# First full version of the two-layer graph kernel: split-precision adjacency products, MLP and merge, layernorm, pair-weighted node mixing, second adjacency pass

A Trainium2 kernel in raw Bass, reviewed for correctness before it was run.

## The reference

~~~python
import numpy as np
import jax
import jax.numpy as jnp
def _softmax(x, axis=-1):
    return jax.nn.softmax(x, axis=axis)
def _gelu(x):
    return jax.nn.gelu(x, approximate=True)
def _silu(x):
    return jax.nn.silu(x)
def _sigmoid(x):
    return jax.nn.sigmoid(x)
def _layernorm(x, axis=-1, eps=1e-05):
    m = jnp.mean(x, axis=axis, keepdims=True)
    v = jnp.var(x, axis=axis, keepdims=True)
    return (x - m) / jnp.sqrt(v + eps)
def _scatter_add(tgt, idx, src, axis=0):
    return tgt.at[idx].add(src)
def _segment_sum(src, seg, n):
    return jax.ops.segment_sum(src, seg, n)
kernel_name = 'mk_adj_preln_d2_adj_r2_fa40a3'
def setup_inputs(seed: int=0):
    np.random.seed(seed)
    _w = jnp.asarray
    def _rec_inputs():
        import jax
        import jax.numpy as jnp
        _gk = jax.random.key(seed)
        x = -0.0005207 + 1.001 * jax.random.normal(jax.random.fold_in(_gk, 1), (4096, 128), jnp.float32)
        _a = jax.random.bernoulli(jax.random.fold_in(_gk, 2), 0.000488281, (4096, 4096))
        _a = jnp.logical_or(_a, jnp.eye(4096, dtype=bool))
        _af = _a.astype(jnp.float32)
        _af = _af * jax.random.uniform(jax.random.fold_in(_gk, 3), (4096, 4096), jnp.float32, 0.05, 1)
        adj = _af
        return (x, adj)
    x, adj = _rec_inputs()
    def _L0_gnn_setup():
        import jax, jax.numpy as jnp
        import numpy as np
        N = 4096
        D = 128
        L = 3
        def _cxin_conv(x, a, eps, W, b):
            ax = a @ x
            h = ax + (1.0 + eps[0]) * ax
            for i in range(L):
                h = jax.nn.relu(h @ W[i].T + b[i])
            return h
        key = jax.random.key(seed)
        ks = jax.random.split(key, 8)
        s = 1.0 / np.sqrt(D)
        return {'x1': jax.random.normal(ks[0], (N, D), jnp.float32), 'x2': jax.random.normal(ks[1], (N, D), jnp.float32), 'G1': jax.random.uniform(ks[2], (N, N), jnp.float32), 'G2': jax.random.uniform(ks[3], (N, N), jnp.float32), 'eps1': jnp.zeros((1,), jnp.float32), 'eps2': jnp.zeros((1,), jnp.float32), 'W1': jax.random.normal(ks[4], (L, D, D), jnp.float32) * s, 'b1': jnp.zeros((L, D), jnp.float32), 'W2': jax.random.normal(ks[5], (L, D, D), jnp.float32) * s, 'b2': jnp.zeros((L, D), jnp.float32), 'Wm': jax.random.normal(ks[6], (D, 2 * D), jnp.float32) * (1.0 / np.sqrt(2 * D)), 'bm': jnp.zeros((D,), jnp.float32)}
    _L0_gnn_all = _L0_gnn_setup()
    _L0_gnn_in = {k: v for k, v in _L0_gnn_all.items() if k in ('x2', 'eps1', 'eps2', 'W1', 'b1', 'W2', 'b2', 'Wm', 'bm')}
    del _L0_gnn_all
    def _L1_gnn_setup():
        import jax, jax.numpy as jnp
        import numpy as np
        N = 10000
        D = 128
        F = 128
        K = F // 8
        key = jax.random.key(seed)
        k1, k2, k3, k4, k5 = jax.random.split(key, 5)
        h = jax.random.normal(k1, (N, D), dtype=jnp.float32)
        adj = jax.random.uniform(k2, (N, N), dtype=jnp.float32)
        W1 = jax.random.normal(k3, (D, K), dtype=jnp.float32) * 0.05
        W2 = jax.random.normal(k4, (K, D, F), dtype=jnp.float32) * 0.05
        b = jax.random.normal(k5, (K, F), dtype=jnp.float32) * 0.05
        return {'h': h, 'adj': adj, 'W1': W1, 'W2': W2, 'b': b}
    _L1_gnn_all = _L1_gnn_setup()
    _L1_gnn_in = {k: v for k, v in _L1_gnn_all.items() if k in ('W1', 'W2', 'b')}
    del _L1_gnn_all
    return {'x': x, 'adj': adj, 'L0_gnn_x2': _L0_gnn_in['x2'], 'L0_gnn_eps1': _L0_gnn_in['eps1'], 'L0_gnn_eps2': _L0_gnn_in['eps2'], 'L0_gnn_W1': _L0_gnn_in['W1'], 'L0_gnn_b1': _L0_gnn_in['b1'], 'L0_gnn_W2': _L0_gnn_in['W2'], 'L0_gnn_b2': _L0_gnn_in['b2'], 'L0_gnn_Wm': _L0_gnn_in['Wm'], 'L0_gnn_bm': _L0_gnn_in['bm'], 'L1_gnn_W1': _L1_gnn_in['W1'], 'L1_gnn_W2': _L1_gnn_in['W2'], 'L1_gnn_b': _L1_gnn_in['b']}
def reference(x, adj, L0_gnn_x2, L0_gnn_eps1, L0_gnn_eps2, L0_gnn_W1, L0_gnn_b1, L0_gnn_W2, L0_gnn_b2, L0_gnn_Wm, L0_gnn_bm, L1_gnn_W1, L1_gnn_W2, L1_gnn_b):
    import jax
    import jax.numpy as jnp
    def _L0_gnn_ref(x1, x2, G1, G2, eps1, eps2, W1, b1, W2, b2, Wm, bm):
        import jax, jax.numpy as jnp
        import numpy as np
        N = 4096
        D = 128
        L = 3
        def _cxin_conv(x, a, eps, W, b):
            ax = a @ x
            h = ax + (1.0 + eps[0]) * ax
            for i in range(L):
                h = jax.nn.relu(h @ W[i].T + b[i])
            return h
        out1 = _cxin_conv(x1, G1, eps1, W1, b1)
        out2 = _cxin_conv(x2, G2, eps2, W2, b2)
        merged = jnp.concatenate((out1, out2), axis=1)
        return merged @ Wm.T + bm
    def _L1_gnn_ref(h, adj, W1, W2, b):
        import jax, jax.numpy as jnp
        import numpy as np
        N = 10000
        D = 128
        F = 128
        K = F // 8
        node = h @ W1
        hw = jnp.einsum('nc,kcf->nkf', h, W2)
        x = jnp.einsum('nk,nkf->nf', node, hw)
        x = adj @ x
        x = x + node @ b
        return jax.nn.relu(x)
    h = jnp.maximum(_layernorm(x, axis=-1), 0.0)
    x = x + _L0_gnn_ref(h, L0_gnn_x2, adj, adj, L0_gnn_eps1, L0_gnn_eps2, L0_gnn_W1, L0_gnn_b1, L0_gnn_W2, L0_gnn_b2, L0_gnn_Wm, L0_gnn_bm)
    h = jnp.maximum(_layernorm(x, axis=-1), 0.0)
    x = x + _L1_gnn_ref(h, adj, L1_gnn_W1, L1_gnn_W2, L1_gnn_b)
    return x
_drawn_inputs = setup_inputs
def setup_inputs(seed=0):
    import zlib
    import numpy as np
    out = dict(_drawn_inputs(seed))
    spreads = {'L0_gnn_b1': (0.0, 0.1), 'L0_gnn_b2': (0.0, 0.1), 'L0_gnn_bm': (0.0, 0.1)}
    factors = {}
    for name, (base, spread) in spreads.items():
        noise = np.random.default_rng([zlib.crc32(name.encode()), seed]).standard_normal(out[name].shape)
        drawn = base * np.exp(spread * noise) if base else spread * noise
        out[name] = jnp.asarray(drawn.astype(out[name].dtype))
    for name, factor in factors.items():
        out[name] = (out[name] * factor).astype(out[name].dtype)
    return out
~~~

## The kernel

A first version; none has passed the check yet.

The kernel computes both pre-norm graph layers in one launch on raw engine queues with hand-placed semaphores. The transposed adjacency streams through a four-slot ring. Scalar and Vector split each chunk into float32r high and low parts, and Tensor forms each product from three float32r matmuls. While Tensor works on the next block's adjacency product, the previous block's MLP, merge, layernorm, pair products and weighted sums are slotted between its chunks. The second pass reuses the layer-one operand buffers for the mixed features, then adds the node bias, applies the relu and adds the residual before storing.

~~~python
from contextlib import ExitStack
import concourse.bass as bass
from concourse import mybir
F32 = mybir.dt.float32
F32R = mybir.dt.float32r
ALU = mybir.AluOpType
ACT = mybir.ActivationFunctionType
AX_X = mybir.AxisListType.X
P = 128
D = 128
BLOCK = 512
TILES = BLOCK // P
PER_CHUNK = 2
RING = 4
LAYERS = 3
LN_EPS = 1e-5
LN_STEPS = 11
def two_layer_graph_kernel(nc, x, adj_t, x2, eps1, eps2, mlp1_w, mlp1_b, mlp2_w, mlp2_b, merge_w, merge_b,
                           node_w, node_w_t, pair_w, node_bias, out):
    N = x.shape[0]
    NODE_TILES = N // P
    BLOCKS = N // BLOCK
    CHUNKS = NODE_TILES // PER_CHUNK
    K = node_w.shape[1]
    QK = BLOCK // D
    QUARTERS = K // QK
    AUX = D + K
    PAIRS = BLOCKS // 2
    LAG = 3
    x_tiles = x.rearrange("(t p) d -> p t d", p=P)
    x2_tiles = x2.rearrange("(t p) d -> p t d", p=P)
    out_tiles = out.rearrange("(b t p) d -> b p t d", p=P, t=TILES)
    with ExitStack() as ctx:
        def sb(name, shape, dt=F32):
            return ctx.enter_context(nc.sbuf_tensor(name, shape, dt))
        def sem(name):
            return ctx.enter_context(nc.semaphore(name))
        adj_raw = sb("adj_raw", [P, RING, PER_CHUNK * BLOCK])
        adj_hi = sb("adj_hi", [P, RING, PER_CHUNK * BLOCK], F32R)
        adj_lo = sb("adj_lo", [P, RING, PER_CHUNK * BLOCK], F32R)
        h_hi = sb("h_hi", [P, NODE_TILES, D], F32R)
        h_lo = sb("h_lo", [P, NODE_TILES, D], F32R)
        x2_hi = sb("x2_hi", [P, NODE_TILES, D], F32R)
        x2_lo = sb("x2_lo", [P, NODE_TILES, D], F32R)
        y_hi, y_lo = h_hi, h_lo
        y = sb("y", [P, NODE_TILES, D])
        x_res = sb("x_res", [P, NODE_TILES, D])
        node_b = sb("node_b", [P, NODE_TILES, D])
        pair_hi = sb("pair_hi", [P, K * D], F32R)
        pair_lo = sb("pair_lo", [P, K * D], F32R)
        aux_hi = sb("aux_hi", [P, AUX], F32R)
        aux_lo = sb("aux_lo", [P, AUX], F32R)
        w1_f32 = sb("w1_f32", [P, K])
        w1t_f32 = sb("w1t_f32", [K, D])
        nb_f32 = sb("nb_f32", [K, D])
        mlp_w = sb("mlp_w", [P, 2, LAYERS, D])
        mlp_b = sb("mlp_b", [P, 2, LAYERS])
        mrg_w = sb("mrg_w", [P, 2, D])
        bm_all = sb("bm_all", [P, D])
        scale = sb("scale", [P, 2])
        ident = sb("ident", [P, P])
        ln_eps = sb("ln_eps", [P, 1])
        act = [sb("act1", [P, BLOCK]), sb("act2", [P, BLOCK])]
        cen = sb("cen", [P, TILES, D])
        sq = sb("sq", [P, TILES, D])
        normed = sb("normed", [P, TILES, D])
        h2t_hi = sb("h2t_hi", [P, BLOCK], F32R)
        h2t_lo = sb("h2t_lo", [P, BLOCK], F32R)
        node = sb("node", [P, TILES, K])
        prod = sb("prod", [P, QUARTERS, QK, D])
        psums = sb("psums", [P, QK, D])
        stat = sb("stat", [P, 8, TILES])
        row_sum, mean, sq_sum, var, std, rstd, newton = (stat[:, n, :] for n in range(7))
        out_buf = [sq, normed]
        bank = [ctx.enter_context(nc.psum_tensor(f"bank{n}", [P, BLOCK], F32)) for n in range(8)]
        acc_h, acc_x2 = bank[0], bank[1]
        acc_y = [bank[0], bank[1]]
        mlp_acc = [bank[2], bank[3]]
        pair_acc = bank[4:8]
        merged, turned = bank[4], bank[5]
        out_acc = [bank[6], bank[7]]
        raw_full = [sem(f"raw_full{n}") for n in range(RING)]
        hi_ready = sem("hi_ready")
        lo_ready = sem("lo_ready")
        chunk_used = sem("chunk_used")
        x_in = [sem(f"x_in{n}") for n in range(2)]
        weights_in = sem("weights_in")
        pair_in = sem("pair_in")
        consts = sem("consts")
        ln_step = sem("ln_step")
        ln_sq = sem("ln_sq")
        ln_std = sem("ln_std")
        h_hi_ready = sem("h_hi_ready")
        h_lo_ready = sem("h_lo_ready")
        res_ready = sem("res_ready")
        x2_hi_ready = sem("x2_hi_ready")
        x2_lo_ready = sem("x2_lo_ready")
        scale_ready = sem("scale_ready")
        w1b_acc = sem("w1b_acc")
        aux_hi_ready = sem("aux_hi_ready")
        aux_lo_ready = sem("aux_lo_ready")
        pair_hi_ready = sem("pair_hi_ready")
        pair_lo_ready = sem("pair_lo_ready")
        acc_h_done = sem("acc_h_done")
        act_ready = [sem("act1_ready"), sem("act2_ready")]
        mlp_done = [sem("mlp1_done"), sem("mlp2_done")]
        merge_done = sem("merge_done")
        turn_done = sem("turn_done")
        h2t_hi_ready = sem("h2t_hi_ready")
        h2t_lo_ready = sem("h2t_lo_ready")
        aux_done = sem("aux_done")
        node_ready = sem("node_ready")
        pair_done = sem("pair_done")
        prod_done = sem("prod_done")
        sum_step = sem("sum_step")
        y_hi_ready = sem("y_hi_ready")
        y_lo_ready = sem("y_lo_ready")
        accy_out = sem("accy_out")
        back_done = sem("back_done")
        biased = sem("biased")
        out_ready = sem("out_ready")
        out_stored = [sem(f"out_stored{n}") for n in range(2)]
        SUM_STEPS = QUARTERS + 1
        BANKS = TILES * QUARTERS
        block = ctx.enter_context(nc.Block())
        @block.sync
        def _(sp):
            def load_chunk(blk, source, c, wait):
                if wait:
                    sp.wait_ge(lo_ready, blk * CHUNKS + c - RING + 1)
                sp.dma_start(adj_raw[:, c % RING, :], adj_t[source, c]).then_inc(raw_full[c % RING], 16)
            for c in range(CHUNKS):
                load_chunk(0, 0, c, c >= RING)
            with sp.Fori(0, BLOCKS - 1) as b:
                for c in range(CHUNKS):
                    load_chunk(b + 1, b + 1, c, True)
            with sp.Fori(0, BLOCKS) as b:
                for c in range(CHUNKS):
                    load_chunk(b + BLOCKS, b, c, True)
        @block.gpsimd
        def _(pool):
            nc.gpsimd.memset(ln_eps[:], LN_EPS).then_inc(consts, 1)
            nc.gpsimd.memset(ident[:], 0.0).then_inc(consts, 1)
            pool.wait_ge(consts, 2)
            nc.gpsimd.affine_select(out=ident[:], in_=ident[:], compare_op=ALU.not_equal, fill=1.0, base=0,
                                    pattern=[[-1, P]], channel_multiplier=1).then_inc(consts, 1)
            pool.wait_ge(weights_in, 16 * 11)
            for g in range(BLOCKS):
                t = slice(g * TILES, (g + 1) * TILES)
                pool.wait_ge(x2_hi_ready, g + 1)
                nc.gpsimd.tensor_tensor(x2_lo[:, t, :], y[:, t, :], x2_hi[:, t, :].bitcast(F32),
                                        ALU.subtract).then_inc(x2_lo_ready, 1)
                pool.wait_ge(ln_step, LN_STEPS * g + 4)
                bm = bm_all[:].rearrange("p (o d) -> p o d", o=1).to_broadcast([P, TILES, D])
                nc.gpsimd.tensor_tensor(x_res[:, t, :], x_res[:, t, :], bm, ALU.add).then_inc(res_ready, 1)
            for n in range(QUARTERS):
                cols = slice(n * BLOCK, (n + 1) * BLOCK)
                pool.wait_ge(pair_hi_ready, n + 1)
                done = nc.gpsimd.tensor_tensor(pair_lo[:, cols], prod[:, n, :, :].rearrange("p k f -> p (k f)"),
                                               pair_hi[:, cols].bitcast(F32), ALU.subtract)
                done.then_inc(pair_lo_ready, 1)
            nc.gpsimd.memset(psums[:, 0, 0:1], 0.0).then_inc(sum_step, SUM_STEPS)
            def sum_tile(b, j):
                banks = b * BANKS + j * QUARTERS + 1
                steps = (b * TILES + (j + 1)) * SUM_STEPS
                pool.wait_ge(prod_done, banks + 2)
                pool.wait_ge(sum_step, steps)
                nc.gpsimd.tensor_tensor(psums[:], prod[:, 0], prod[:, 1], ALU.add).then_inc(sum_step, 1)
                for q in range(2, QUARTERS):
                    pool.wait_ge(prod_done, banks + q + 1)
                    pool.wait_ge(sum_step, steps + q - 1)
                    nc.gpsimd.tensor_tensor(psums[:], psums[:], prod[:, q], ALU.add).then_inc(sum_step, 1)
                pool.wait_ge(sum_step, steps + QUARTERS - 1)
                nc.gpsimd.tensor_tensor(psums[:, 0:2], psums[:, 0:2], psums[:, 2:4], ALU.add).then_inc(sum_step, 1)
                pool.wait_ge(sum_step, steps + QUARTERS)
                nc.gpsimd.tensor_tensor(y[:, bass.ds(b * TILES + j, 1), :], psums[:, 0:1], psums[:, 1:2],
                                        ALU.add).then_inc(sum_step, 1)
            with pool.Fori(0, BLOCKS) as b:
                for j in range(TILES):
                    sum_tile(b, j)
            def store(b, parity):
                pool.wait_ge(out_ready, b + 2)
                pool.dma_start(out_tiles[b], out_buf[parity][:]).then_inc(out_stored[parity], 16)
            with pool.Fori(0, PAIRS) as pair:
                for parity in range(2):
                    store(pair * 2 + parity, parity)
            for parity in range(2):
                pool.wait_ge(out_stored[parity], 16 * (PAIRS + 1))
        @block.scalar
        def _(sc):
            for half in range(2):
                t = slice(half * NODE_TILES // 2, (half + 1) * NODE_TILES // 2)
                sc.dma_start(x_res[:, t, :], x_tiles[:, t, :]).then_inc(x_in[0], 16)
                sc.dma_start(y[:, t, :], x2_tiles[:, t, :]).then_inc(x_in[1], 16)
            for br, (w, bias, e) in enumerate(((mlp1_w, mlp1_b, eps1), (mlp2_w, mlp2_b, eps2))):
                sc.dma_start(mlp_w[:, br], w).then_inc(weights_in, 16)
                sc.dma_start(mlp_b[:, br], bias).then_inc(weights_in, 16)
                sc.dma_start(scale[:, br:br + 1], e.rearrange("(o e) -> o e", o=1).to_broadcast([P, 1])).then_inc(weights_in, 16)
            sc.dma_start(mrg_w[:], merge_w).then_inc(weights_in, 16)
            sc.dma_start(bm_all[:], merge_b.rearrange("(o e) -> o e", o=1).to_broadcast([P, D])).then_inc(weights_in, 16)
            sc.dma_start(w1_f32[:], node_w).then_inc(weights_in, 16)
            sc.dma_start(w1t_f32[:], node_w_t).then_inc(weights_in, 16)
            sc.dma_start(nb_f32[:], node_bias).then_inc(weights_in, 16)
            sc.dma_start(prod[:].rearrange("p q k f -> p (q k f)"), pair_w).then_inc(pair_in, 16)
            def adj_hi_part(blk, c, held):
                sc.wait_ge(raw_full[c % RING], (blk * (CHUNKS // RING) + c // RING + 1) * 16)
                if held:
                    sc.wait_ge(chunk_used, blk * CHUNKS + c - RING + 1)
                nc.scalar.activation(adj_hi[:, c % RING, :], adj_raw[:, c % RING, :], ACT.Copy).then_inc(hi_ready, 1)
            def ln_square(g):
                sc.wait_ge(ln_step, g * LN_STEPS + 4)
                nc.scalar.activation(sq[:], cen[:], ACT.Square).then_inc(ln_sq, 1)
            def ln_root(g):
                sc.wait_ge(ln_step, g * LN_STEPS + 6)
                nc.scalar.activation(std, var, ACT.Sqrt).then_inc(ln_std, 1)
            def take_acc(b, br):
                if br == 0:
                    sc.wait_ge(acc_h_done, b + 1)
                else:
                    sc.wait_ge(chunk_used, (b + 1) * CHUNKS)
                nc.scalar.activation(act[br][:], (acc_h, acc_x2)[br][:], ACT.Copy,
                                     scale=scale[:, br:br + 1]).then_inc(act_ready[br], 1)
            def mlp_relu(b, layer):
                for br in range(2):
                    sc.wait_ge(mlp_done[br], b * LAYERS + layer + 1)
                    nc.scalar.activation(act[br][:], mlp_acc[br][:], ACT.Relu,
                                         bias=mlp_b[:, br, layer:layer + 1]).then_inc(act_ready[br], 1)
            def take_turned(b):
                sc.wait_ge(turn_done, b + 1)
                nc.scalar.activation(h2t_hi[:], turned[:], ACT.Copy).then_inc(h2t_hi_ready, 1)
            def take_aux(b):
                for half in range(2):
                    got = mlp_acc[half][:, 0:2 * AUX].rearrange("p (t c) -> p t c", t=2)
                    sc.wait_ge(aux_done, b * 2 + half + 1)
                    nc.scalar.activation(node_b[:, bass.ds(b * TILES + 2 * half, 2), :], got[:, :, 0:D], ACT.Copy)
                    nc.scalar.activation(node[:, 2 * half:2 * half + 2, :], got[:, :, D:AUX],
                                         ACT.Copy).then_inc(node_ready, 1)
            def node_work(b):
                return {LAG - 1: [lambda: take_acc(b, 0), lambda: take_acc(b, 1)],
                        LAG: [lambda: mlp_relu(b, 0)],
                        LAG + 1: [lambda: mlp_relu(b, 1)],
                        LAG + 2: [lambda: mlp_relu(b, 2)],
                        LAG + 4: [lambda: ln_square(b + BLOCKS)],
                        LAG + 5: [lambda: ln_root(b + BLOCKS)],
                        LAG + 7: [lambda: take_turned(b)],
                        LAG + 8: [lambda: take_aux(b)]}
            nc.scalar.wait_ge(consts, 3)
            nc.scalar.activation(std[:, 0:1], ln_eps[:], ACT.Sqrt)
            def first_part(g):
                t = slice(g * TILES, (g + 1) * TILES)
                sc.wait_ge(x_in[1], 16 * 2 if g >= BLOCKS // 2 else 16)
                nc.scalar.activation(x2_hi[:, t, :], y[:, t, :], ACT.Copy).then_inc(x2_hi_ready, 1)
                ln_square(g)
                ln_root(g)
                sc.wait_ge(ln_step, (g + 1) * LN_STEPS)
                nc.scalar.activation(h_hi[:, t, :], normed[:], ACT.Copy).then_inc(h_hi_ready, 1)
            first_part(0)
            for c in range(CHUNKS):
                adj_hi_part(0, c, c >= RING)
                if c % 2 == 1 and c // 2 + 1 < BLOCKS:
                    first_part(c // 2 + 1)
            sc.wait_ge(pair_in, 16)
            for n in range(QUARTERS):
                nc.scalar.activation(pair_hi[:, n * BLOCK:(n + 1) * BLOCK], prod[:, n, :, :].rearrange("p k f -> p (k f)"),
                                     ACT.Copy).then_inc(pair_hi_ready, 1)
            sc.wait_ge(weights_in, 16 * 11)
            nc.scalar.activation(aux_hi[:, D:AUX], w1_f32[:], ACT.Copy).then_inc(aux_hi_ready, 1)
            sc.wait_ge(w1b_acc, 1)
            nc.scalar.activation(aux_hi[:, 0:D], bank[2][:, 0:D], ACT.Copy).then_inc(aux_hi_ready, 1)
            sc.wait_ge(scale_ready, 1)
            with sc.Fori(0, BLOCKS - 1) as b:
                work = node_work(b)
                for c in range(CHUNKS):
                    adj_hi_part(b + 1, c, True)
                    for step in work.get(c, []):
                        step()
            def y_hi_part(g):
                t = slice(g * TILES, (g + 1) * TILES)
                sc.wait_ge(sum_step, (g * TILES + TILES + 1) * SUM_STEPS)
                sc.wait_ge(chunk_used, BLOCKS * CHUNKS)
                nc.scalar.activation(y_hi[:, t, :], y[:, t, :], ACT.Copy).then_inc(y_hi_ready, 1)
            work = node_work(BLOCKS - 1)
            for c in range(CHUNKS):
                adj_hi_part(BLOCKS, c, True)
                if c == LAG - 1:
                    y_hi_part(0)
                for step in work.get(c, []):
                    step()
                if c >= LAG - 1 and c - LAG + 2 < BLOCKS - 1:
                    y_hi_part(c - LAG + 2)
            def take_accy(b, parity):
                sc.wait_ge(chunk_used, (b + BLOCKS + 1) * CHUNKS)
                nc.scalar.activation(act[parity][:], acc_y[parity][:], ACT.Copy).then_inc(accy_out, 1)
            def second_pass_block(b, parity):
                for c in range(CHUNKS):
                    adj_hi_part(b + BLOCKS, c, True)
                    if c == LAG - 1:
                        take_accy(b - 1, 1 - parity)
            y_hi_part(BLOCKS - 1)
            second_pass_block(1, 1)
            with sc.Fori(0, PAIRS - 1) as pair:
                second_pass_block(pair * 2 + 2, 0)
                second_pass_block(pair * 2 + 3, 1)
            take_accy(BLOCKS - 1, 1)
        @block.vector
        def _(ve):
            def adj_lo_part(blk, c, held):
                ve.wait_ge(hi_ready, blk * CHUNKS + c + 1)
                if held:
                    ve.wait_ge(chunk_used, blk * CHUNKS + c - RING + 1)
                nc.vector.tensor_tensor(adj_lo[:, c % RING, :], adj_raw[:, c % RING, :],
                                        adj_hi[:, c % RING, :].bitcast(F32), ALU.subtract).then_inc(lo_ready, 1)
            def over_row(v):
                return v.rearrange("p (t o) -> p t o", o=1).to_broadcast([P, TILES, D])
            def ln_centre(g, rows):
                at = g * LN_STEPS
                ve.wait_ge(ln_step, at + 1)
                nc.vector.tensor_reduce(row_sum, rows, AX_X, ALU.add).then_inc(ln_step, 1)
                ve.wait_ge(ln_step, at + 2)
                nc.vector.tensor_scalar(mean, row_sum, 1.0 / D, None, ALU.mult).then_inc(ln_step, 1)
                ve.wait_ge(ln_step, at + 3)
                nc.vector.tensor_tensor(cen[:], rows, over_row(mean), ALU.subtract).then_inc(ln_step, 1)
            def ln_variance(g):
                at = g * LN_STEPS + 4
                ve.wait_ge(ln_sq, g + 1)
                nc.vector.tensor_reduce(sq_sum, sq[:], AX_X, ALU.add).then_inc(ln_step, 1)
                ve.wait_ge(ln_step, at + 1)
                nc.vector.tensor_scalar(var, sq_sum, 1.0 / D, LN_EPS, ALU.mult, ALU.add).then_inc(ln_step, 1)
            def ln_scale(g):
                at = g * LN_STEPS + 6
                ve.wait_ge(ln_std, g + 1)
                nc.vector.reciprocal(rstd, std).then_inc(ln_step, 1)
                ve.wait_ge(ln_step, at + 1)
                nc.vector.tensor_tensor(newton, rstd, rstd, ALU.mult).then_inc(ln_step, 1)
                ve.wait_ge(ln_step, at + 2)
                nc.vector.scalar_tensor_tensor(newton, newton, -0.5, var, ALU.mult, ALU.mult).then_inc(ln_step, 1)
                ve.wait_ge(ln_step, at + 3)
                nc.vector.scalar_tensor_tensor(rstd, newton, 1.5, rstd, ALU.add, ALU.mult).then_inc(ln_step, 1)
                ve.wait_ge(ln_step, at + 4)
                nc.vector.scalar_tensor_tensor(normed[:], cen[:], 0.0, over_row(rstd), ALU.max,
                                               ALU.mult).then_inc(ln_step, 1)
            def add_residual(b):
                t = bass.ds(b * TILES, TILES)
                ve.wait_ge(merge_done, b + 1)
                nc.vector.tensor_tensor(x_res[:, t, :], merged[:].rearrange("p (t d) -> p t d", t=TILES),
                                        x_res[:, t, :], ALU.add).then_inc(ln_step, 1)
                ln_centre(b + BLOCKS, x_res[:, t, :])
            def h2t_lo_part(b):
                ve.wait_ge(h2t_hi_ready, b + 1)
                nc.vector.tensor_tensor(h2t_lo[:], turned[:], h2t_hi[:].bitcast(F32),
                                        ALU.subtract).then_inc(h2t_lo_ready, 1)
            def weigh(b, n):
                j, q = n // QUARTERS, n % QUARTERS
                ve.wait_ge(pair_done, b * BANKS + n + 1)
                ve.wait_ge(node_ready, b * 2 + j // 2 + 1)
                ve.wait_ge(sum_step, (b * TILES + j) * SUM_STEPS + max(q, 1))
                coef = node[:, j, q * QK:(q + 1) * QK].rearrange("p (k o) -> p k o", o=1).to_broadcast([P, QK, D])
                nc.vector.tensor_tensor(prod[:, q], pair_acc[q][:].rearrange("p (k f) -> p k f", k=QK), coef,
                                        ALU.mult).then_inc(prod_done, 1)
            def node_work(b):
                work = {LAG + 3: [lambda: add_residual(b)],
                        LAG + 4: [lambda: ln_variance(b + BLOCKS)],
                        LAG + 5: [lambda: ln_scale(b + BLOCKS)],
                        LAG + 7: [lambda: h2t_lo_part(b)]}
                for n in range(BANKS):
                    at = min(LAG + 8 + n // 3, CHUNKS - 1)
                    work.setdefault(at, []).append(lambda n=n: weigh(b, n))
                return work
            nc.vector.memset(newton, 0.0).then_inc(prod_done, 1)
            nc.vector.memset(mean, 0.0).then_inc(out_ready, 1)
            for parity in range(2):
                nc.vector.memset(stat[:, 7, parity:parity + 1], 0.0).then_inc(out_stored[parity], 16)
            def first_part(g):
                t = slice(g * TILES, (g + 1) * TILES)
                ve.wait_ge(x_in[0], 16 * 2 if g >= BLOCKS // 2 else 16)
                if g > 0:
                    ve.wait_ge(h_hi_ready, g)
                nc.vector.memset(stat[:, 7, 2:3], 0.0).then_inc(ln_step, 1)
                ln_centre(g, x_res[:, t, :])
                ln_variance(g)
                ln_scale(g)
                ve.wait_ge(h_hi_ready, g + 1)
                nc.vector.tensor_tensor(h_lo[:, t, :], normed[:], h_hi[:, t, :].bitcast(F32),
                                        ALU.subtract).then_inc(h_lo_ready, 1)
            first_part(0)
            for c in range(CHUNKS):
                adj_lo_part(0, c, c >= RING)
                if c % 2 == 1 and c // 2 + 1 < BLOCKS:
                    first_part(c // 2 + 1)
            ve.wait_ge(weights_in, 16 * 11)
            nc.vector.tensor_scalar(scale[:], scale[:], 2.0, None, ALU.add).then_inc(scale_ready, 1)
            ve.wait_ge(aux_hi_ready, 2)
            nc.vector.tensor_tensor(aux_lo[:, D:AUX], w1_f32[:], aux_hi[:, D:AUX].bitcast(F32), ALU.subtract)
            nc.vector.tensor_tensor(aux_lo[:, 0:D], bank[2][:, 0:D], aux_hi[:, 0:D].bitcast(F32),
                                    ALU.subtract).then_inc(aux_lo_ready, 1)
            ve.wait_ge(res_ready, BLOCKS)
            ve.wait_ge(pair_lo_ready, QUARTERS)
            with ve.Fori(0, BLOCKS - 1) as b:
                work = node_work(b)
                for c in range(CHUNKS):
                    adj_lo_part(b + 1, c, True)
                    for step in work.get(c, []):
                        step()
            def y_lo_part(g):
                t = slice(g * TILES, (g + 1) * TILES)
                ve.wait_ge(y_hi_ready, g + 1)
                nc.vector.tensor_tensor(y_lo[:, t, :], y[:, t, :], y_hi[:, t, :].bitcast(F32),
                                        ALU.subtract).then_inc(y_lo_ready, 1)
            work = node_work(BLOCKS - 1)
            for c in range(CHUNKS):
                adj_lo_part(BLOCKS, c, True)
                if c == LAG - 1:
                    y_lo_part(0)
                if c >= LAG - 1 and c - LAG + 2 < BLOCKS - 1:
                    y_lo_part(c - LAG + 2)
                for step in work.get(c, []):
                    step()
            y_lo_part(BLOCKS - 1)
            def finish(b, parity):
                t = bass.ds(b * TILES, TILES)
                ve.wait_ge(back_done, b + 1)
                nc.vector.tensor_tensor(cen[:], out_acc[parity][:].rearrange("p (t d) -> p t d", t=TILES),
                                        node_b[:, t, :], ALU.add).then_inc(biased, 1)
                ve.wait_ge(biased, b + 1)
                ve.wait_ge(out_stored[parity], (b - parity) * 8 + 16)
                nc.vector.scalar_tensor_tensor(out_buf[parity][:], cen[:], 0.0, x_res[:, t, :], ALU.max,
                                               ALU.add).then_inc(out_ready, 1)
            def second_pass_block(b, parity):
                for c in range(CHUNKS):
                    adj_lo_part(b + BLOCKS, c, True)
                    if c == LAG + 2:
                        finish(b - 1, 1 - parity)
            second_pass_block(1, 1)
            with ve.Fori(0, PAIRS - 1) as pair:
                second_pass_block(pair * 2 + 2, 0)
                second_pass_block(pair * 2 + 3, 1)
            finish(BLOCKS - 1, 1)
        @block.tensor
        def _(pe):
            def exact(acc, hi, lo, right_hi, right_lo, start, stop):
                nc.tensor.matmul(acc, hi, right_hi, start=start, stop=False)
                nc.tensor.matmul(acc, hi, right_lo, start=False, stop=False)
                return nc.tensor.matmul(acc, lo, right_hi, start=False, stop=stop)
            def times_adj(acc, hi, lo, c):
                for n in range(PER_CHUNK):
                    k = c * PER_CHUNK + n
                    cols = slice(n * BLOCK, (n + 1) * BLOCK)
                    done = exact(acc[:], hi[:, k, :], lo[:, k, :], adj_hi[:, c % RING, cols],
                                 adj_lo[:, c % RING, cols], start=(k == 0), stop=(k == NODE_TILES - 1))
                return done
            def first_pass_chunk(blk, c):
                last = c == CHUNKS - 1
                pe.wait_ge(lo_ready, blk * CHUNKS + c + 1)
                done = times_adj(acc_h, h_hi, h_lo, c)
                if last:
                    done.then_inc(acc_h_done, 1)
                done = times_adj(acc_x2, x2_hi, x2_lo, c)
                done.then_inc(chunk_used, 1)
            def mlp_layer(b, layer):
                for br in range(2):
                    pe.wait_ge(act_ready[br], b * (LAYERS + 1) + layer + 1)
                    nc.tensor.matmul(mlp_acc[br][:], mlp_w[:, br, layer, :], act[br][:], start=True,
                                     stop=True).then_inc(mlp_done[br], 1)
            def merge(b):
                for br in range(2):
                    pe.wait_ge(act_ready[br], (b + 1) * (LAYERS + 1))
                pe.wait_ge(prod_done, b * BANKS + 1)
                for j in range(TILES):
                    cols = slice(j * P, (j + 1) * P)
                    for br in range(2):
                        done = nc.tensor.matmul(merged[:, cols], act[br][:, cols], mrg_w[:, br, :],
                                                start=(br == 0), stop=(br == 1))
                done.then_inc(merge_done, 1)
            def turn(b):
                pe.wait_ge(ln_step, (b + BLOCKS + 1) * LN_STEPS)
                for j in range(TILES):
                    done = nc.tensor.transpose(turned[:, j * P:(j + 1) * P], normed[:, j, :], ident[:])
                done.then_inc(turn_done, 1)
            def aux(b):
                pe.wait_ge(h2t_lo_ready, b + 1)
                for j in range(TILES):
                    at = (j % 2) * AUX
                    cols = slice(j * P, (j + 1) * P)
                    done = exact(mlp_acc[j // 2][:, at:at + AUX], h2t_hi[:, cols], h2t_lo[:, cols], aux_hi[:],
                                 aux_lo[:], start=True, stop=True)
                    if j % 2 == 1:
                        done.then_inc(aux_done, 1)
            def pair_bank(b, n):
                j, q = n // QUARTERS, n % QUARTERS
                cols, basis = slice(j * P, (j + 1) * P), slice(q * BLOCK, (q + 1) * BLOCK)
                if n >= QUARTERS:
                    pe.wait_ge(prod_done, b * BANKS + n - QUARTERS + 2)
                exact(pair_acc[q][:], h2t_hi[:, cols], h2t_lo[:, cols], pair_hi[:, basis], pair_lo[:, basis],
                      start=True, stop=True).then_inc(pair_done, 1)
            def node_work(b):
                work = {0: [lambda: mlp_layer(b, 0)],
                        1: [lambda: mlp_layer(b, 1)],
                        2: [lambda: mlp_layer(b, 2)],
                        3: [lambda: merge(b)],
                        6: [lambda: turn(b)],
                        7: [lambda: aux(b)]}
                for n in range(BANKS):
                    work.setdefault(min(8 + n // 3, CHUNKS - 1), []).append(lambda n=n: pair_bank(b, n))
                return work
            pe.wait_ge(weights_in, 16 * 11)
            nc.tensor.matmul(bank[2][:, 0:D], w1t_f32[:], nb_f32[:], start=True, stop=True).then_inc(w1b_acc, 1)
            for c in range(CHUNKS):
                if c % 2 == 0:
                    pe.wait_ge(h_lo_ready, c // 2 + 1)
                    pe.wait_ge(x2_lo_ready, c // 2 + 1)
                first_pass_chunk(0, c)
            pe.wait_ge(aux_lo_ready, 1)
            pe.wait_ge(pair_lo_ready, QUARTERS)
            with pe.Fori(0, BLOCKS - 1) as b:
                work = node_work(b)
                for c in range(CHUNKS):
                    first_pass_chunk(b + 1, c)
                    for step in work.get(c, []):
                        step()
            def second_pass_chunk(b, c, parity):
                pe.wait_ge(lo_ready, (b + BLOCKS) * CHUNKS + c + 1)
                done = times_adj(acc_y[parity], y_hi, y_lo, c)
                done.then_inc(chunk_used, 1)
            work = node_work(BLOCKS - 1)
            for c in range(CHUNKS):
                if c % 2 == 0:
                    pe.wait_ge(y_lo_ready, c // 2 + 1)
                if c == 0:
                    pe.wait_ge(act_ready[0], (BLOCKS - 1) * (LAYERS + 1) + 1)
                second_pass_chunk(0, c, 0)
                for step in work.get(c, []):
                    step()
            def turn_back(b, parity):
                pe.wait_ge(accy_out, b + 1)
                pe.wait_ge(out_ready, b - parity + 1)
                for j in range(TILES):
                    cols = slice(j * P, (j + 1) * P)
                    done = nc.tensor.transpose(out_acc[parity][:, cols], act[parity][:, cols], ident[:])
                done.then_inc(back_done, 1)
            def second_pass_block(b, parity):
                for c in range(CHUNKS):
                    second_pass_chunk(b, c, parity)
                    if c == 1:
                        turn_back(b - 1, 1 - parity)
            second_pass_block(1, 1)
            with pe.Fori(0, PAIRS - 1) as pair:
                second_pass_block(pair * 2 + 2, 0)
                second_pass_block(pair * 2 + 3, 1)
            turn_back(BLOCKS - 1, 1)
def kernel(**inputs):
    import numpy as np
    import concourse.bacc as bacc
    from concourse.bass_utils import run_bass_kernel_spmd
    def plain(a):
        return np.ascontiguousarray(a)
    adj = np.asarray(inputs["adj"])
    n = adj.shape[0]
    blocks, chunks = n // BLOCK, n // (P * PER_CHUNK)
    adj_t = adj.reshape(blocks, BLOCK, chunks, PER_CHUNK, P).transpose(0, 2, 4, 3, 1)
    arrays = {
        "x": plain(inputs["x"]),
        "adj_t": plain(adj_t).reshape(blocks, chunks, P, PER_CHUNK * BLOCK),
        "x2": plain(inputs["L0_gnn_x2"]),
        "eps1": plain(inputs["L0_gnn_eps1"]),
        "eps2": plain(inputs["L0_gnn_eps2"]),
        "mlp1_w": plain(np.asarray(inputs["L0_gnn_W1"]).transpose(2, 0, 1)),
        "mlp1_b": plain(np.asarray(inputs["L0_gnn_b1"]).T),
        "mlp2_w": plain(np.asarray(inputs["L0_gnn_W2"]).transpose(2, 0, 1)),
        "mlp2_b": plain(np.asarray(inputs["L0_gnn_b2"]).T),
        "merge_w": plain(np.asarray(inputs["L0_gnn_Wm"]).reshape(D, 2, D).transpose(2, 1, 0)),
        "merge_b": plain(inputs["L0_gnn_bm"]),
        "node_w": plain(inputs["L1_gnn_W1"]),
        "node_w_t": plain(np.asarray(inputs["L1_gnn_W1"]).T),
        "pair_w": plain(np.asarray(inputs["L1_gnn_W2"]).transpose(1, 0, 2)).reshape(D, -1),
        "node_bias": plain(inputs["L1_gnn_b"]),
    }
    nc = bacc.Bacc("TRN2", target_bir_lowering=False, num_devices=1)
    args = [nc.dram_tensor(name, a.shape, mybir.dt.from_np(a.dtype), kind="ExternalInput").ap()
            for name, a in arrays.items()]
    out = nc.dram_tensor("out", (n, D), F32, kind="ExternalOutput").ap()
    two_layer_graph_kernel(nc, *args, out)
    result = run_bass_kernel_spmd(nc, [arrays], core_ids=[0])
    return result.results[0]["out"]
~~~

## The check

The check is the build for the chip, then a run in the instruction-level simulator with its race detector on. The run must end, and the outputs must be finite and agree with the reference within bounds. The ways it can end:

A. it passes
B. a data race: two accesses to the same memory (SBUF, PSUM or DRAM) that nothing orders, a PSUM bank conflict among them
C. a semaphore race: a wait that different increments can meet, or an increment or clear that is not ordered with a wait and can change what the wait sees
D. deadlock or hang: instructions wait on each other for ever, whether the build finds the cycle, the simulator stops, or the run times out
E. NaN or inf turns up in an output or on the way
F. wrong values: finite, but they differ from the reference by more than the check allows
G. a read of memory that was never written or still holds another tile's data, or an access out of bounds
H. the build refuses the kernel: no space, an operand or instruction that the hardware rules do not allow, or a check of the builder such as low-precision accumulation
I. the chip stops the program with an error

## The review, before the run

Constants: 8 blocks, 16 chunks per block, ring 4, 4 tiles, 4 quarters, LAG 3.

**Least trusted: `acc_h`/`acc_x2` (banks 0 and 1) between first-pass blocks.**
- Tensor writes them in `first_pass_chunk(b + 1, 0)` with `start=(k == 0)`. Scalar reads block b's result in `take_acc(b, br)`.
- The only wait before the write is `pe.wait_ge(lo_ready, blk * CHUNKS + c + 1)`.
- For b=0 that is lo_ready >= 17. It implies Vector's lo(1,0) and Scalar's hi(1,0).
- Scalar runs hi(1,0), hi(1,1), hi(1,2) and only then `take_acc(0, 0)` (key `LAG - 1`). lo_ready 17 therefore says nothing about that read. Only lo(1,3), value 20, would.
- Tensor's wait on `act_ready[br]` is in `mlp_layer(b, 0)`, which is issued after the chunk 0 matmuls.
- `acc_h_done` and `chunk_used` order write before read, never read before the next write.
- The second pass has the missing edge: `if c == 0: pe.wait_ge(act_ready[0], ...)`. The first-pass loop has none.
- Timing probably hides this, since six h matmuls precede the bank 1 overwrite. Nothing orders it, on all seven trips. The Trainium skill's PSUM page says a Tensor write beside a Scalar read in one bank is an error, not an arbitrated access.

**Second suspicion: `x_in`.**
- Both halves of x increment `x_in[0]`, are issued together and are never separated. Yet `ve.wait_ge(x_in[0], ... else 16)` takes 16 to mean that half 0 landed. x2 does the same on `x_in[1]`.
- The Trainium skill's DMA page says increments from two in-flight transfers can mix, so 16 need not mean the first is complete.
- Both transfers are on the same Scalar queue. A detector that treats a queue as FIFO would accept this; otherwise it is a semaphore race, reached earlier in the run.

**Checked and found safe**
- Adjacency ring: reload waits for lo of chunk G-4. hi and lo writes wait `chunk_used >= G-3`. There is one transfer in flight per `raw_full` slot.
- `weights_in`: 6+5=11 transfers, always waited at 176.
- `ln_step`: 11 increments per group. Every same-engine dependency in `ln_centre`, `ln_variance` and `ln_scale` has its wait.
- `sum_step`: primed 5, then 5 per tile. `weigh` waits 5T+max(q,1), matching Pool's reads of `prod[q]` for the tile before.
- `prod_done`: primed 1. `pair_bank` reuses a bank after weigh n-4. `merge` waits for the whole previous block, which covers `merged` and `turned` on banks 4 and 5.
- Banks 2 and 3: the setup product is released by `aux_lo_ready`, MLP layers by `act_ready`. `take_aux` precedes the next `take_acc` in Scalar order.
- Banks 6 and 7: the last weighs precede `y_hi_part(7)`, then `accy_out`, then `turn_back`.
- Second-pass banks 0 and 1: `turn_back(b-2)` consumes `accy_out` before block b writes.
- `y_hi` aliasing `h_hi`: Scalar waits `chunk_used >= 128`, and Vector follows `y_hi_ready`.
- `out_buf`: by count alone, waits of (b-parity)*8+16 match the primed 16 plus one store per pair.
- `ident`: Tensor does not wait on `consts`, but later Pool work in `x2_lo_ready` covers it.
- Deadlock: hi and lo run at most four chunks ahead. One case is `pair_bank` 15 at chunk 13, needing weigh 11, which needs chunk 10 used and `pair_bank` 11 at chunk 11. It closes.
- Accumulation groups in `merged` and the aux banks run one after another, so later bank-wide clears lose no live sum.

**Build.** SBUF totals about 212,640 bytes per partition against about 212,800, so it fits narrowly. Compute increments of 5 and 16 are a small risk.

**Numerics.** The high/low products drop only low×low. The Newton step corrects the reciprocal root. 2+eps, W1·b and the weight transposes match the reference.

Chances: A 4%, B 50%, C 24%, D 3%, E 1%, F 3%, G 2%, H 12%, I 1%.

Forecast: B

## The result

The version failed with a semaphore race.

~~~text
SemaphoreRace: DVE (I-1275) waits for semaphore $107 x_in0 >= 16, which can be met by Activation (I-594) (incremented it to 16) and also by Activation (I-596) (incremented it to 32): on hardware the wait may pass after either.
~~~

## The repair

A later version passed the same check. Against the failing version:

~~~diff
--- before.py
+++ after.py
@@ -84,6 +84,7 @@
         lo_ready = sem("lo_ready")
         chunk_used = sem("chunk_used")
         x_in = [sem(f"x_in{n}") for n in range(2)]
+        x2_in = [sem(f"x2_in{n}") for n in range(2)]
         weights_in = sem("weights_in")
         pair_in = sem("pair_in")
         consts = sem("consts")
@@ -105,6 +106,7 @@
         act_ready = [sem("act1_ready"), sem("act2_ready")]
         mlp_done = [sem("mlp1_done"), sem("mlp2_done")]
         merge_done = sem("merge_done")
+        x0_kept = sem("x0_kept")
         turn_done = sem("turn_done")
         h2t_hi_ready = sem("h2t_hi_ready")
         h2t_lo_ready = sem("h2t_lo_ready")
@@ -134,9 +136,23 @@
             with sp.Fori(0, BLOCKS - 1) as b:
                 for c in range(CHUNKS):
                     load_chunk(b + 1, b + 1, c, True)
-            with sp.Fori(0, BLOCKS) as b:
+            for c in range(CHUNKS):
+                load_chunk(BLOCKS, 0, c, True)
+            def store(b, parity):
+                sp.wait_ge(out_ready, b + 2)
+                sp.dma_start(out_tiles[b], out_buf[parity][:]).then_inc(out_stored[parity], 16)
+            def second_pass_block(b, parity):
                 for c in range(CHUNKS):
                     load_chunk(b + BLOCKS, b, c, True)
+                    if c == LAG + RING + 3:
+                        store(b - 1, 1 - parity)
+            second_pass_block(1, 1)
+            with sp.Fori(0, PAIRS - 1) as pair:
+                second_pass_block(pair * 2 + 2, 0)
+                second_pass_block(pair * 2 + 3, 1)
+            store(BLOCKS - 1, 1)
+            for parity in range(2):
+                sp.wait_ge(out_stored[parity], 16 * (PAIRS + 1))
         @block.gpsimd
         def _(pool):
             nc.gpsimd.memset(ln_eps[:], LN_EPS).then_inc(consts, 1)
@@ -176,22 +192,16 @@
                 nc.gpsimd.tensor_tensor(y[:, bass.ds(b * TILES + j, 1), :], psums[:, 0:1], psums[:, 1:2],
                                         ALU.add).then_inc(sum_step, 1)
             with pool.Fori(0, BLOCKS) as b:
+                pool.wait_ge(ln_step, (b + BLOCKS) * LN_STEPS + 1)
+                nc.gpsimd.tensor_copy(x_res[:, bass.ds(b * TILES, TILES), :], normed[:]).then_inc(x0_kept, 1)
                 for j in range(TILES):
                     sum_tile(b, j)
-            def store(b, parity):
-                pool.wait_ge(out_ready, b + 2)
-                pool.dma_start(out_tiles[b], out_buf[parity][:]).then_inc(out_stored[parity], 16)
-            with pool.Fori(0, PAIRS) as pair:
-                for parity in range(2):
-                    store(pair * 2 + parity, parity)
-            for parity in range(2):
-                pool.wait_ge(out_stored[parity], 16 * (PAIRS + 1))
         @block.scalar
         def _(sc):
             for half in range(2):
                 t = slice(half * NODE_TILES // 2, (half + 1) * NODE_TILES // 2)
-                sc.dma_start(x_res[:, t, :], x_tiles[:, t, :]).then_inc(x_in[0], 16)
-                sc.dma_start(y[:, t, :], x2_tiles[:, t, :]).then_inc(x_in[1], 16)
+                sc.dma_start(x_res[:, t, :], x_tiles[:, t, :]).then_inc(x_in[half], 16)
+                sc.dma_start(y[:, t, :], x2_tiles[:, t, :]).then_inc(x2_in[half], 16)
             for br, (w, bias, e) in enumerate(((mlp1_w, mlp1_b, eps1), (mlp2_w, mlp2_b, eps2))):
                 sc.dma_start(mlp_w[:, br], w).then_inc(weights_in, 16)
                 sc.dma_start(mlp_b[:, br], bias).then_inc(weights_in, 16)
@@ -248,7 +258,7 @@
             nc.scalar.activation(std[:, 0:1], ln_eps[:], ACT.Sqrt)
             def first_part(g):
                 t = slice(g * TILES, (g + 1) * TILES)
-                sc.wait_ge(x_in[1], 16 * 2 if g >= BLOCKS // 2 else 16)
+                sc.wait_ge(x2_in[g // (BLOCKS // 2)], 16)
                 nc.scalar.activation(x2_hi[:, t, :], y[:, t, :], ACT.Copy).then_inc(x2_hi_ready, 1)
                 ln_square(g)
                 ln_root(g)
@@ -342,9 +352,9 @@
             def add_residual(b):
                 t = bass.ds(b * TILES, TILES)
                 ve.wait_ge(merge_done, b + 1)
-                nc.vector.tensor_tensor(x_res[:, t, :], merged[:].rearrange("p (t d) -> p t d", t=TILES),
+                nc.vector.tensor_tensor(normed[:], merged[:].rearrange("p (t d) -> p t d", t=TILES),
                                         x_res[:, t, :], ALU.add).then_inc(ln_step, 1)
-                ln_centre(b + BLOCKS, x_res[:, t, :])
+                ln_centre(b + BLOCKS, normed[:])
             def h2t_lo_part(b):
                 ve.wait_ge(h2t_hi_ready, b + 1)
                 nc.vector.tensor_tensor(h2t_lo[:], turned[:], h2t_hi[:].bitcast(F32),
@@ -360,7 +370,7 @@
             def node_work(b):
                 work = {LAG + 3: [lambda: add_residual(b)],
                         LAG + 4: [lambda: ln_variance(b + BLOCKS)],
-                        LAG + 5: [lambda: ln_scale(b + BLOCKS)],
+                        LAG + 5: [lambda: ve.wait_ge(x0_kept, b + 1), lambda: ln_scale(b + BLOCKS)],
                         LAG + 7: [lambda: h2t_lo_part(b)]}
                 for n in range(BANKS):
                     at = min(LAG + 8 + n // 3, CHUNKS - 1)
@@ -372,7 +382,7 @@
                 nc.vector.memset(stat[:, 7, parity:parity + 1], 0.0).then_inc(out_stored[parity], 16)
             def first_part(g):
                 t = slice(g * TILES, (g + 1) * TILES)
-                ve.wait_ge(x_in[0], 16 * 2 if g >= BLOCKS // 2 else 16)
+                ve.wait_ge(x_in[g // (BLOCKS // 2)], 16)
                 if g > 0:
                     ve.wait_ge(h_hi_ready, g)
                 nc.vector.memset(stat[:, 7, 2:3], 0.0).then_inc(ln_step, 1)
@@ -448,12 +458,16 @@
                     done = exact(acc[:], hi[:, k, :], lo[:, k, :], adj_hi[:, c % RING, cols],
                                  adj_lo[:, c % RING, cols], start=(k == 0), stop=(k == NODE_TILES - 1))
                 return done
-            def first_pass_chunk(blk, c):
+            def first_pass_chunk(blk, c, before=None):
                 last = c == CHUNKS - 1
                 pe.wait_ge(lo_ready, blk * CHUNKS + c + 1)
+                if c == 0 and before is not None:
+                    pe.wait_ge(act_ready[0], before * (LAYERS + 1) + 1)
                 done = times_adj(acc_h, h_hi, h_lo, c)
                 if last:
                     done.then_inc(acc_h_done, 1)
+                if c == 0 and before is not None:
+                    pe.wait_ge(act_ready[1], before * (LAYERS + 1) + 1)
                 done = times_adj(acc_x2, x2_hi, x2_lo, c)
                 done.then_inc(chunk_used, 1)
             def mlp_layer(b, layer):
@@ -514,7 +528,7 @@
             with pe.Fori(0, BLOCKS - 1) as b:
                 work = node_work(b)
                 for c in range(CHUNKS):
-                    first_pass_chunk(b + 1, c)
+                    first_pass_chunk(b + 1, c, before=b)
                     for step in work.get(c, []):
                         step()
             def second_pass_chunk(b, c, parity):
~~~

## Which parts matter

Each of these was run through the same check:

- only the part of the repair at lines 87 to 108 (from `weights_in = sem("weights_in")`) of the failing version: failed with a semaphore race, as before
- only the part of the repair at lines 375 to 454 (from `ve.wait_ge(x_in[0], 16 * 2 if g >= BLOCKS // 2 else 16)`) of the failing version: failed with a semaphore race, as before
- the repair without its part at lines 137 to 188 (from `with sp.Fori(0, BLOCKS) as b:`) of the failing version: deadlocked ("DeadlockException: Deadlock detected! / simulate(): machine quiescent with 14 timeline(s) still parked — deadlock: /   core 0 I-1619: parked on SemWait { wait: SyncWait { sync_type: semaphore, id: 134, ant_name: Some("x0_kept"), wait_mode: sem_ge_reg, wait_value: None, wait_reg: Some("DVE_tmp_1529") }, receive_overhead_ns: 11 }")
- the repair without its part at lines 193 to 251 (from `sc.dma_start(x_res[:, t, :], x_tiles[:, t, :]).then_inc(x_in[0], 16)`) of the failing version: failed with a semaphore race, as before
- the repair without its part at lines 345 to 363 (from `nc.vector.tensor_tensor(x_res[:, t, :], merged[:].rearrange("p (t d) -`) of the failing version: failed with a data race ("RaceCondition: Single-core race (core 0) / WRITE(x_res) without proper synchronization with prior op READ(x_res) which is DVE instruction #128, but this WRITE is only synchronized with DVE instructions through #127. / Prior Instruction I-1794 : DVE TensorReduce wait:S[ln_step]>=R[DVE_tmp_1791] out=[dt.float32@stat_set:[[32, 128], [1, 4]]] in=[dt.float32@x_res_set:R[DVE_tmp_1785][[4096, 128], [128, 4], [1, 128]]] op=AluOpType.add axis=AxisListType.X  update:S[ln_step]++1")
- the repair without its part at lines 457 to 517 (from `done = times_adj(acc_x2, x2_hi, x2_lo, c)`) of the failing version: failed with a data race ("PsumBankConflict: PSUM bank conflict (core 0): PE WRITE(bank0) and the earlier Activation READ(bank0) both use PSUM bank 0, partitions 0-31, and nothing orders them: the earlier instruction is Activation instruction #75 and engine PE is only synchronized with Activation instructions through #72. Two engines may not access one 2048-byte PSUM bank within the same 32-partition quadrant at the same time, reads included and whether or not their bytes overlap (here partitions 0-127 on Activation and 0-127 on PE): the bank is one single-ported RAM per partition")

## Why

**The fault.** Scalar starts both halves of x on one semaphore. The loop `for half in range(2):` ends each x load with `.then_inc(x_in[0], 16)`, with no wait between the two loads. Vector's `first_part` then runs `ve.wait_ge(x_in[0], 16 * 2 if g >= BLOCKS // 2 else 16)`. For groups 0 to 3 the value is 16, and it is meant to say that half 0 has landed.

Only two transfers touch `x_in[0]`, so its total is 32. By the tool's message, I-594 takes it to 16 and I-596 to 32, so they are the loads of half 0 and half 1. Nothing makes half 1 wait for half 0, so either can bring the count to 16.

Being on one queue does not help. The Trainium skill's page "DMA: Bandwidth & Descriptors" says the 16 engines post their increments independently, so a count of 16 can mix both transfers. The wait for 32 is sound, because it is the full total. `weights_in` is sound for the same reason: eleven transfers, always waited at 176.

**What removes it.** The x loads now use `x_in[half]` and Vector waits `x_in[g // (BLOCKS // 2)]` for 16. Each semaphore gets one transfer, so 16 names that transfer. This is a cure, not a silencing. The runs show that Vector's new wait without the new loads is not enough; none keeps the new loads with the old wait:
- The repair without its part at lines 193 to 251 fails as before, since both loads still add to `x_in[0]`.
- The part at lines 375 to 454 alone, which holds Vector's new wait, also fails as before.
- The new semaphore declarations alone change nothing.

The x2 loads had the same shape on `x_in[1]`, waited by Scalar, and got `x2_in`. The message does not name that pair, and no run isolates it.

**A second fault lay behind the first.** The repair without lines 457 to 517 never passes `before=b`, so Tensor gets no `act_ready` wait at chunk 0. It stops with a PSUM conflict on bank 0.

The message's numbers can be counted on Scalar. Sixteen DMA starts plus 1 + 8×4 + 16 + 4 + 2 = 55 activations make 71. Counting those starts, #72 is the high part of chunk 0 of block 1, the last thing `lo_ready >= 17` implies. Then #73 and #74 are chunks 1 and 2, and #75 is `take_acc(0, 0)` reading bank 0. The waits on `act_ready[0]` and `act_ready[1]` order Tensor after those reads.

**Parts not shown to be needed.** The repair also stages the residual in `normed`, has Pool copy it to `x_res` under `x0_kept`, and moves the stores to the sync queue. Two runs touch this, but each breaks the repair's own pairing:
- Without lines 137 to 188, Vector waits for `x0_kept` before `ln_scale`. No line left increments it, so there is no holder and the run deadlocks.
- Without lines 345 to 363, Pool's new copy writes `x_res` after the add's increment. Vector's next instruction, the TensorReduce of `ln_centre`, still reads `x_res`. Counted out, Vector's #127 is the first `add_residual` and #128 that reduce.

Neither run shows that the original in-place residual or the Pool stores were faulty. Dropping all of these lines together, keeping only the `x_in`, `x2_in` and `before` changes, was not run.

## On a chip

It can do harm on a chip: Vector could centre rows of x that have not landed, and the layernorm would come out wrong. This rests on the same DMA page, which explains why two transfers in flight on one semaphore can meet a wait early and reports stale partitions seen on trn2 in one test program. No run of this kernel on a chip is shown.

## The review in hindsight

The review named the cause and chose another letter. Under "Second suspicion: `x_in`" it gave the exact wait, the two unseparated increments and the rule that 16 need not mean the first transfer is complete.

The step that went wrong is "A detector that treats a queue as FIFO would accept this". That possible leniency was given weight without support, although the page it had just cited counts completions per engine. It even noted that the race would be "reached earlier in the run". The question was which fault comes first, so C should have led B. The code shows the order plainly: `first_part(0)` on Vector waits on `x_in[0]` before any first-pass adjacency product.

Its leading suspicion was right in substance. The run without the `before=b` part hit the bank 0 conflict, and its instruction numbers match the review's chain from `lo_ready` 17 to a read three instructions later. That fault is met later in the run.

## What to carry to other kernels

When several DMAs that may be in flight together add to one semaphore, check that each wait is for the total of all that may have been issued by then, or that each has its own semaphore; a wait for a partial total does not name a transfer, even on one queue. When two faults are both real, order them by where the run meets them before forecasting. For an accumulator bank reused by the next block, look for a wait from the last reader to the next writer: a wait on the new input says nothing about that read when the reader's engine issues it later in its own stream.
